# A change to a kernel

A Trainium2 kernel in raw Bass. Each change is traced through the code before it is run; then its result is given, and at the end why.

## The inputs

From the reference program:

~~~python
kernel_name = 'mk_seq_preln_d1_jaxref_r8_4b14d4'
_drawn_inputs = setup_inputs
def setup_inputs(seed: int=0):
    np.random.seed(seed)
    _w = jnp.asarray
    def _L0_attn_setup():
        import jax, jax.numpy as jnp
        import numpy as np
        HEADS = 16
        def _fm(t):
            return jax.nn.elu(t) + 1.0
        key = jax.random.key(seed)
        ks = jax.random.split(key, 9)
        B, N, D = (4, 1024, 128)
        s = 1.0 / np.sqrt(D)
        return {'x': jax.random.normal(ks[0], (B, N, D), dtype=jnp.float32), 'wq': jax.random.normal(ks[1], (D, D), dtype=jnp.float32) * s, 'bq': jnp.zeros((D,), dtype=jnp.float32), 'wk': jax.random.normal(ks[2], (D, D), dtype=jnp.float32) * s, 'bk': jnp.zeros((D,), dtype=jnp.float32), 'wv': jax.random.normal(ks[3], (D, D), dtype=jnp.float32) * s, 'bv': jnp.zeros((D,), dtype=jnp.float32), 'wo': jax.random.normal(ks[4], (D, D), dtype=jnp.float32) * s, 'bo': jnp.zeros((D,), dtype=jnp.float32)}
    _L0_attn_in = _L0_attn_setup()
    def _L0_ffn_setup():
        import jax, jax.numpy as jnp
        import numpy as np
        B, S, D, E, F = (2, 256, 128, 8, 512)
        key = jax.random.key(seed)
        ks = jax.random.split(key, 4)
        return {'hidden_states': jax.random.normal(ks[0], (B, S, D), dtype=jnp.float32), 'Wr': jax.random.normal(ks[1], (D, E), dtype=jnp.float32) * (1.0 / np.sqrt(D)), 'W1': jax.random.normal(ks[2], (E, D, F), dtype=jnp.float32) * (1.0 / np.sqrt(D)), 'b1': jnp.zeros((E, F), dtype=jnp.float32), 'W2': jax.random.normal(ks[3], (E, F, D), dtype=jnp.float32) * (1.0 / np.sqrt(F)), 'b2': jnp.zeros((E, D), dtype=jnp.float32)}
    _L0_ffn_in = _L0_ffn_setup()
    _d = {'L0_attn_x': _L0_attn_in['x'], 'L0_attn_wq': _L0_attn_in['wq'], 'L0_attn_bq': _L0_attn_in['bq'], 'L0_attn_wk': _L0_attn_in['wk'], 'L0_attn_bk': _L0_attn_in['bk'], 'L0_attn_wv': _L0_attn_in['wv'], 'L0_attn_bv': _L0_attn_in['bv'], 'L0_attn_wo': _L0_attn_in['wo'], 'L0_attn_bo': _L0_attn_in['bo'], 'L0_ffn_Wr': _L0_ffn_in['Wr'], 'L0_ffn_W1': _L0_ffn_in['W1'], 'L0_ffn_b1': _L0_ffn_in['b1'], 'L0_ffn_W2': _L0_ffn_in['W2'], 'L0_ffn_b2': _L0_ffn_in['b2']}
    _x0 = _d['L0_attn_x']
    _d['L0_attn_x'] = jax.random.normal(jax.random.fold_in(jax.random.key(seed), 1), (4, 512, 128), dtype=_x0.dtype)
    del _x0
    return _d
def setup_inputs(seed=0):
    import zlib
    import numpy as np
    out = dict(_drawn_inputs(seed))
    spreads = {'L0_attn_bq': (0.0, 2.0),
     'L0_attn_bk': (0.0, 2.0),
     'L0_attn_bv': (0.0, 0.1),
     'L0_attn_bo': (0.0, 0.1),
     'L0_ffn_b1': (0.0, 0.314),
     'L0_ffn_b2': (0.0, 0.1)}
    factors = {}
    for name, (base, spread) in spreads.items():
        noise = np.random.default_rng([zlib.crc32(name.encode()), seed]).standard_normal(out[name].shape)
        drawn = base * np.exp(spread * noise) if base else spread * noise
        out[name] = jnp.asarray(drawn.astype(out[name].dtype))
    for name, factor in factors.items():
        out[name] = (out[name] * factor).astype(out[name].dtype)
    return out
~~~

## The kernel

This version passes the check below. Parts that the changes do not touch are left out, as marked.

~~~python
from contextlib import ExitStack
import concourse.bass as bass
from concourse import mybir
F32 = mybir.dt.float32
F16 = mybir.dt.float16
BF16 = mybir.dt.bfloat16
I32 = mybir.dt.int32
U32 = mybir.dt.uint32
ALU = mybir.AluOpType
ACT = mybir.ActivationFunctionType
AX_X = mybir.AxisListType.X
P = 128
HEADS = 16
LN_EPS = 1e-5
DEN_EPS = 1e-6
WARM_START = (8, 3)
WARM_LAST = (2, 9, 2, 11, 4)
def preln_linear_attention_moe(nc, x, wcat, bias, W1, b1, W2, b2, out):
    B, N, D = x.shape
    E, _, F = W1.shape
    assert D == P and N % P == 0 and F % P == 0
    J = N // P
    T = B * J
    TOK = B * N
    HD = D // HEADS
    FC = F // P
    SLOT_TILES = T + E - 1
    AHEAD = (1, 2, J)
    BEHIND = (1, 2, J)
    def sure(blocks):
        return -(-(blocks * P - E * (P - 1)) // P)
    EARLY = sure((B - 1) * J)
    LATE = SLOT_TILES - EARLY
    MIDDLE = sure((B - 1) * J + BEHIND[-2]) - EARLY
    RING = 4
    W1_RING = EARLY
    HB_ACT = 3
    W1_ACT = 3
    GROUP = 4
    H_RING = 4
    SHIFTED, SCALE, PROB, NUMBER = D, D + 1, D + 2, D + 3
    ROW = D + 4
    REGION = 2 * TOK
    REGION_SHIFT = 12
    DE = D + E
    ND = D + HEADS
    VW = E + ND
    CNT = J * E
    SKIP = 2 * TOK
    WQ, WK, WR, WV, WO, WOR, BO = 0, D, 2 * D, 2 * D + E, 3 * D + E, 4 * D + E, 4 * D + 2 * E
    QUAD = 32
    BANK = 512
    NEAREST = 1.5 * 2 ** 23
    LV = max(len(AHEAD), len(BEHIND))
    SEG = LV * E - 1
    assert REGION == 1 << REGION_SHIFT and REGION >= TOK + P and E & (E - 1) == 0
    with ExitStack() as ctx:
        def sb(name, shape, dt=F32):
            return ctx.enter_context(nc.sbuf_tensor(name, shape, dt))
        def sem(name):
            return ctx.enter_context(nc.semaphore(name))
        rows_dram = nc.dram_tensor("routed_rows", [(E + 1) * REGION, ROW], F32, kind="Internal").ap()
# ... lines 63 to 81 left out
        before = sb("before", [P, P], F16)
# ... lines 83 to 89 left out
        tile_no = sb("tile_no", [P, LATE, SEG])
# ... lines 91 to 143 left out
        count_b = sb("count_b", [P, len(BEHIND) * E])
        width_b = sb("width_b", [P, len(BEHIND) * E])
        incl_b = sb("incl_b", [P, len(BEHIND) * E])
        past_b = sb("past_b", [P, LATE, len(BEHIND) * E - 1])
        step_b = sb("step_b", [P, 2, len(BEHIND) * E - 1])
        stepped_b = sb("stepped_b", [P, 2, LATE, len(BEHIND) * E - 1])
        stepped_c = sb("stepped_c", [P, MIDDLE, len(BEHIND) * E - 1])
        stepped_cn = sb("stepped_cn", [P, MIDDLE])
        start_c = sb("start_c", [P, MIDDLE], I32)
        stepped_n = sb("stepped_n", [P, 2, LATE])
        start_own = sb("start_own", [P, LATE], I32)
        last_first = sb("last_first", [P, 1])
        start_b = sb("start_b", [P, LATE], I32)
# ... lines 157 to 160 left out
        slot = sb("slot", [P, SLOT_TILES, ROW])
        hb = sb("hb", [P, H_RING, D])
# ... lines 163 to 165 left out
        psum = ctx.enter_context(nc.psum_tensor("psum", [P, 8 * BANK], F32))
        def bank(i, start=0, size=BANK):
            return psum[:, i * BANK + start:i * BANK + start + size]
# ... lines 169 to 189 left out
        ALONE = (0, SLOT_TILES - 1)
# ... lines 191 to 222 left out
        steps_s, early_ch, late_ch, early_expert, early_start, late_expert, late_start = (
            sem("steps_s"), sem("early_ch"), sem("late_ch"), sem("early_expert"), sem("early_start"), sem("late_expert"),
            sem("late_start"))
        slot_in = [sem(f"slot_in{i}") for i in range(SLOT_TILES)]
        y_out = sem("y_out")
        h_s, tT_mm, tT_s, w1_s, w1a_s = sem("h_s"), sem("tT_mm"), sem("tT_s"), sem("w1_s"), sem("w1a_s")
        ha_s, exp_ch, middle_start = sem("ha_s"), sem("exp_ch"), sem("middle_start")
        half_mm, hid_mm, hid_s, y_mm, xb_s, y_s = sem("half_mm"), sem("hid_mm"), sem("hid_s"), sem("y_mm"), sem("xb_s"), sem("y_s")
        block = ctx.enter_context(nc.Block())
        x_v = x.rearrange("b (p j) d -> b p j d", j=J)
        out_flat = out.rearrange("b n d -> (b n) d")
        xs = slice(0, D)
        def part_of(b, j):
            return min(g for g, end in enumerate(parts_of[b]) if end > j)
        def tiles(b):
            return slice(b * J, (b + 1) * J)
        def tile_values(engine, table, top, cols=slice(None)):
            return nc.values_load_multi_w_load_instructions(
                table[0:1, cols], engines=[engine], min_val=0, max_val=top,
                skip_runtime_bounds_check_because="sums of counts of tokens and tiles, which the shapes bound")[1]
        def late_values(engine, i):
            g = i - EARLY
            return tile_values(engine, expert_b, E - 1, slice(g, min(g + GROUP, LATE)))
        def late_group(i):
            return EARLY <= i < SLOT_TILES and (i - EARLY) % GROUP == 0
        @block.sync
        def _(sp):
            sp.dma_start(x_sb[:, 0:J // 2, :], x_v[0][:, 0:J // 2, :]).then_inc(x0_in[0], 16)
            sp.dma_start(bias_in[:], bias).then_inc(bias_in_s, 16)
            for b in range(1, B):
                sp.dma_start(x_sb[:, tiles(b), :], x_v[b]).then_inc(x_in[b], 16)
            sp.dma_start(b1_sb[:], b1).then_inc(b1_in, 16)
            for h in range(2):
                es = slice(h * E // 2, (h + 1) * E // 2)
                sp.dma_start(w1_sb[:, es, :], W1[es].rearrange("e d f -> d e f")).then_inc(w1_in, 16)
            for c in range(FC):
                sp.dma_start(w2_sb[c][:], W2[:, c * P:(c + 1) * P, :].rearrange("e p d -> p e d")).then_inc(w2_in, 16)
            sp.dma_start(b2_sb[:], b2.rearrange("e d -> (e d)").partition_broadcast(P)).then_inc(b2_in, 16)
            sp.wait_ge(number_s, 2)
            sp.dma_start(rows_dram.rearrange("(r n) c -> r n c", n=REGION)[0:E, REGION - P:, :].rearrange("r p c -> p r c"),
                         pad_rows[:].unsqueeze(1).broadcast_to([P, E, ROW])).then_inc(pads_out, 16)
            def rows_there(b, ends, i):
                low = EARLY if b == B - 1 else 0
                for g, end in enumerate(ends):
                    begin = ends[g - 1] if g else 0
                    first_tile = max(low, sure(b * J + begin)) if g else low
                    if i == first_tile:
                        sp.wait_ge(rows_out[b][g], 16 * (end - begin))
            sp.wait_ge(early_start, 1)
            at = tile_values(mybir.EngineType.SP, start_a, (E + 1) * REGION - P)
            for b in range(B - 2):
                sp.wait_ge(rows_out[b][0], 16 * J)
            for i in range(EARLY):
                rows_there(B - 2, AHEAD, i)
                sp.dma_start(slot[:, i, :], rows_dram[bass.ds(at[i], P), :]).then_inc(slot_in[i], 16)
            def load(i, at):
                rows_there(B - 1, BEHIND, i)
                sp.dma_start(slot[:, i, :], rows_dram[bass.ds(at, P), :]).then_inc(slot_in[i], 16)
            sp.wait_ge(middle_start, 1)
            at = tile_values(mybir.EngineType.SP, start_c, (E + 1) * REGION - P)
            for i in range(MIDDLE):
                load(EARLY + i, at[i])
            sp.wait_ge(late_start, 1)
            sp.wait_ge(pads_out, 16)
            ends = list(range(MIDDLE, LATE, GROUP)) + [LATE]
            for low, high in zip(ends, ends[1:]):
                at = tile_values(mybir.EngineType.SP, start_b, (E + 1) * REGION - P, slice(low, high))
                for i in range(low, high):
                    load(EARLY + i, at[i - low])
            sp.wait_ge(y_out, 16 * SLOT_TILES)
        @block.gpsimd
        def _(pool):
            n = [0]
            def cleared(ins):
                n[0] += 1
                ins.then_inc(pool_set, 1)
                pool.wait_ge(pool_set, n[0])
            def select(t, pattern, cm, op, fill, base=0):
                return pool.affine_select(out=t, in_=t, compare_op=op, fill=fill, base=base, pattern=pattern,
                                          channel_multiplier=cm)
# ... lines 303 to 324 left out
            def x_logits(b):
                pool.wait_ge(v_s, b + 1)
                pool.tensor_tensor(x_lg[:, tiles(b), :], v_sb[:, tiles(b), 0:E],
                                   sd1[:, tiles(b)].unsqueeze(2).broadcast_to([P, J, E]), ALU.mult).then_inc(xlg_s, 1)
            def ln2(b):
                pool.wait_ge(ve2_s, b + 1)
                pool.tensor_tensor(rows[:, tiles(b), SCALE], ve2[:, tiles(b)], minus_half[:], ALU.pow).then_inc(rs2_s, 1)
            def scatter_rows(b, js):
                pool.wait_ge(slot_at_s, b + 1)
                pool.wait_ge(prob_s, b + 1)
                pool.wait_ge(nm2_s, b + 1)
                for j in js:
                    t = b * J + j
                    pool.indirect_dma_start(
                        out=rows_dram, out_offset=bass.IndirectOffsetOnAxis(ap=slot_at[:, t:t + 1].bitcast(U32), axis=0),
                        in_=rows[:, t, :], in_offset=None, bounds_check=(E + 1) * REGION - 1, oob_is_err=False)\
                        .then_inc(rows_out[b][part_of(b, j)], 16)
            def scatter_output(i):
                pool.wait_ge(y_s, i + 1)
                pool.indirect_dma_start(
                    out=out_flat,
                    out_offset=bass.IndirectOffsetOnAxis(ap=slot[:, i, NUMBER:NUMBER + 1].bitcast(U32), axis=0),
                    in_=slot[:, i, xs], in_offset=None, bounds_check=TOK - 1, oob_is_err=False)\
                    .then_inc(y_out, 16)
            hm = head_mask[:, 0:D].rearrange("p (h e) -> p h e", e=HD)
            hs = head_mask[:, D:ND]
# ... lines 351 to 353 left out
            ln1(1)
            select(hm, [[HD, HEADS], [0, HD]], -1, ALU.is_ge, 0.0, base=HD - 1).then_inc(hmask_s, 1)
            select(hs, [[HD, HEADS]], -1, ALU.is_ge, 0.0, base=HD - 1).then_inc(hmask_s, 1)
            ln1(2)
            ln1(3)
# ... lines 359 to 362 left out
            pool.iota(region[:], pattern=[[0, J], [1, E]], base=1, channel_multiplier=0,
                      allow_small_or_imprecise_dtypes=True).then_inc(region_s, 1)
            x_logits(0)
            pool.wait_ge(dve_const, 3)
# ... lines 367 to 370 left out
            pool.iota(tile_row0[:], pattern=[[P, SLOT_TILES]], base=REGION, channel_multiplier=0,
                      allow_small_or_imprecise_dtypes=True).then_inc(tables_s, 1)
            pool.iota(part_no[:], pattern=[[0, 1]], base=0, channel_multiplier=1,
                      allow_small_or_imprecise_dtypes=True).then_inc(tables_s, 1)
            pool.iota(tile_no[:], pattern=[[1, LATE], [0, SEG]], base=0, channel_multiplier=0,
                      allow_small_or_imprecise_dtypes=True).then_inc(tables_s, 1)
            pool.memset(part16[:], 1.0 / P).then_inc(ones16_s, 1)
            pool.memset(round_a[:], 0.5 / P - 0.5).then_inc(ones16_s, 1)
            cleared(pool.memset(round_b[:], 0.5 - 0.5 / P))
            pool.memset(round_b[:, 0:(len(BEHIND) - 1) * E], 0.5 / P - 0.5).then_inc(ones16_s, 1)
            pool.memset(ones_e[:], 1.0).then_inc(tables_s, 1)
            pool.memset(take_incl[:], 0.0).then_inc(tables_s, 1)
# ... lines 383 to 402 left out
        def _(act):
# ... lines 404 to 410 left out
            def normalise(b, js):
                act.wait_ge(x_in[b] if b else x0_in[1], 16)
                act.wait_ge(nmr1_s, b + 1)
                for t in [b * J + j for j in js]:
                    act.activation(xn[:, t, :], x_sb[:, t, :], ACT.Identity, bias=nmr1[:, t:t + 1],
                                   scale=rs1[:, t:t + 1]).then_inc(xn_s, 1)
            def copy_xnT(b):
                act.wait_ge(xnT_mm, b + 1)
                j0 = 0 if b else J // 2
                act.copy(xnT[:, b * J + j0:(b + 1) * J, :],
                         xnT_ps[:, j0 * P:].rearrange("p (j d) -> p j d", d=P)).then_inc(xnT_s, 1)
            def exp_q(b):
                act.wait_ge(q_mm, b + 1)
                act.activation(e_q[:, b % 2, :], q_ps, ACT.Exp, bias=-1.0).then_inc(eq_s, 1)
            def exp_k(b):
                act.wait_ge(k_mm, b + 1)
                act.activation(e_k[:, b % 2 * J:(b % 2 + 1) * J, :], k_ps.rearrange("p (j d) -> p j d", j=J),
                               ACT.Exp, bias=-1.0).then_inc(ek_s, 1)
            def copy_v(b):
                act.wait_ge(v_mm, b + 1)
                act.copy(v_sb[:, tiles(b), 0:DE], v_ps).then_inc(v_s, 1)
            def copy_scT(b):
                act.wait_ge(scT_mm, b + 1)
                act.copy(scT[:, tiles(b), :], scT_ps.rearrange("p (j d) -> p j d", j=J)).then_inc(scT_s, 1)
            def add_eps(b):
                act.wait_ge(nd_mm, b + 1)
                if b == 0:
                    act.wait_ge(eps_s, 1)
                act.activation(den[:, tiles(b), :], nd_ps[:, :, D:ND], ACT.Identity, bias=den_eps[:]).then_inc(den_s, 1)
# ... lines 440 to 458 left out
            def last_x_logits():
                act.wait_ge(sd1_s, 1)
                act.wait_ge(v_s, B)
                for t in range((B - 1) * J, B * J):
                    act.activation(x_lg[:, t, :], v_sb[:, t, 0:E], ACT.Identity, scale=sd1[:, t:t + 1])\
                        .then_inc(xlg_last, 1)
            def stage_w1(i):
                act.copy(w1_st[:, i, :],
                         w1_sb[:].rearrange("p e f -> p (e f)")[:, bass.ds(expert[i] * F, F)]).then_inc(w1a_s, 1)
            for s in range(1, B - 1):
                normalise(s + 1, range(J))
# ... lines 470 to 491 left out
            for i in range(W1_ACT):
                stage_w1(i)
            def normal_rows(i):
                act.wait_ge(slot_in[i], 16)
                act.activation(hb[:, i % H_RING, :], slot[:, i, xs], ACT.Identity, bias=slot[:, i, SHIFTED:SHIFTED + 1],
                               scale=slot[:, i, SCALE:SCALE + 1]).then_inc(ha_s, 1)
            def copy_tT(i):
                act.wait_ge(tT_mm, i + 1)
                act.copy(tT[:, i % RING, :], tT_ps[i % 2][:, 0:P]).then_inc(tT_s, 1)
            def gelu(i):
                for c in range(FC):
                    src = hid2_ps if i in ALONE and c >= FC // 2 else hid_ps[i % 2]
                    if i in ALONE and c == 0:
                        act.wait_ge(half_mm, 1 + ALONE.index(i))
                    elif c == (FC // 2 if i in ALONE else 0):
                        act.wait_ge(hid_mm, i + 1)
                    act.activation(hid[:, i % 2, c, :], src[:, c * P:(c + 1) * P], ACT.Gelu,
                                   bias=b1_sb[:, bass.ds(expert[i] * FC + c, 1)]).then_inc(hid_s, 1)
            act.wait_ge(b1_in, 16)
            normal_rows(0)
            normal_rows(1)
            copy_tT(0)
            act.wait_ge(lms_s, B - 1)
            act.activation(ex[:, tiles(B - 1), :], lms[:, tiles(B - 1), :], ACT.Tanh, scale=0.5).then_inc(ex_s, 1)
            copy_tT(1)
            normal_rows(2)
            gelu(0)
            expert += tile_values(mybir.EngineType.Activation, expert_a, E - 1, slice(W1_ACT, EARLY))
            for i in range(SLOT_TILES):
                if i + 2 < SLOT_TILES:
                    copy_tT(i + 2)
                if i + 1 == EARLY:
                    act.wait_ge(late_expert, 1)
                if late_group(i + 1):
                    expert += late_values(mybir.EngineType.Activation, i + 1)
                if i + 1 < SLOT_TILES:
                    gelu(i + 1)
        @block.vector
        def _(dve):
# ... lines 531 to 553 left out
                def step(ins):
                    c[0] += 1
                    ins.then_inc(bias_ch, 1)
                    dve.wait_ge(bias_ch, c[0])
# ... lines 558 to 569 left out
                def step(ins):
                    c[0] += 1
                    ins.then_inc(bo_ch, 1)
                    dve.wait_ge(bo_ch, c[0])
# ... lines 574 to 580 left out
            def feature_q(b):
                dve.wait_ge(eq_s, b + 1)
                dve.scalar_tensor_tensor(out=qT[:, b, :], in0=e_q[:, b % 2, :], scalar=1.0, in1=q_ps, op0=ALU.min,
                                         op1=ALU.max).then_inc(q_s, 1)
            def feature_k(b):
                dve.wait_ge(ek_s, b + 1)
                dve.scalar_tensor_tensor(out=k_sb[:, tiles(b), :], in0=e_k[:, b % 2 * J:(b % 2 + 1) * J, :], scalar=1.0,
                                         in1=k_ps.rearrange("p (j d) -> p j d", j=J), op0=ALU.min, op1=ALU.max)\
                    .then_inc(k_s, 1)
            def head_blocks(b):
                dve.wait_ge(ks_mm, b + 1)
                if b == 0:
                    dve.wait_ge(hmask_s, 2)
                dve.tensor_tensor(kvd[:, b, :], ks_ps, head_mask[:], ALU.mult).then_inc(kvd_s, 1)
            def inverse(b):
                dve.wait_ge(den_s, b + 1)
                dve.reciprocal(zed[:, tiles(b), :], den[:, tiles(b), :]).then_inc(zed_s, 1)
            def attend(b):
                dve.wait_ge(zed_s, b + 1)
                dve.tensor_tensor(sc[:, tiles(b), :].rearrange("p j (h e) -> p j h e", e=HD),
                                  nd_ps[:, :, 0:D].rearrange("p j (h e) -> p j h e", e=HD),
                                  zed[:, tiles(b), :].unsqueeze(3).broadcast_to([P, J, HEADS, HD]), ALU.mult)\
                    .then_inc(sc_s, 1)
            def residual(b):
                dve.wait_ge(att_mm, b + 1)
                dve.tensor_tensor(rows[:, tiles(b), xs], att_ps[:, :, xs], x_sb[:, tiles(b), :], ALU.add)\
                    .then_inc(x1_s, 1)
                dve.wait_ge(xlg_last if b == B - 1 else xlg_s, J if b == B - 1 else b + 1)
                dve.tensor_tensor(lg[:, tiles(b), :], att_ps[:, :, D:DE], x_lg[:, tiles(b), :], ALU.add)\
                    .then_inc(lg_s, 1)
            def moments2(b):
                dve.wait_ge(x1_s, b + 1)
                for t in range(b * J, (b + 1) * J):
                    dve.bn_stats(st2[:, t, :], rows[:, t, xs]).then_inc(st2_s, 1)
                for t in range(b * J, (b + 1) * J):
                    dve.wait_ge(st2_s, t + 1)
                    dve.bn_aggr(rows[:, t, SHIFTED:SHIFTED + 2], st2[:, t, :]).then_inc(mv2_s, 1)
                dve.wait_ge(mv2_s, J * (b + 1))
                dve.tensor_scalar(ve2[:, tiles(b)], rows[:, tiles(b), SCALE], LN_EPS, None, ALU.add).then_inc(ve2_s, 1)
            def route(b):
                ts = tiles(b)
                dve.wait_ge(lg_s, b + 1)
                dve.tensor_reduce(lmax[:, ts], lg[:, ts, :], AX_X, ALU.max).then_inc(lmax_s, 1)
                dve.wait_ge(lmax_s, b + 1)
                dve.tensor_tensor(lm[:, ts, :], lg[:, ts, :], lmax[:, ts].unsqueeze(2).broadcast_to([P, J, E]),
                                  ALU.subtract).then_inc(lm_s, 1)
            def first_best(b):
                ts = tiles(b)
                dve.wait_ge(lm_s, b + 1)
                if b == 0:
                    dve.wait_ge(region_s, 1)
                dve.scalar_tensor_tensor(out=pick[:, ts, :], in0=lm[:, ts, :], scalar=0.0, in1=region[:],
                                         op0=ALU.is_equal, op1=ALU.mult).then_inc(pick_s, 1)
                dve.wait_ge(pick_s, b + 1)
                dve.tensor_reduce(first[:, ts], pick[:, ts, :], AX_X, ALU.max).then_inc(first_s, 1)
            def choose(b):
                ts = tiles(b)
                dve.wait_ge(first_s, b + 1)
                dve.tensor_tensor(onehot[:, ts, :], region[:], first[:, ts].unsqueeze(2).broadcast_to([P, J, E]),
                                  ALU.is_equal).then_inc(onehot_s, 1)
            def totals(b):
                ts = tiles(b)
                dve.wait_ge(onehot_s, b + 1)
                with nc.allow_low_precision(reason="counts up to the tiles of a batch"):
                    dve.tensor_reduce(total[:, b, :], onehot[:, ts, :].rearrange("p j e -> p e j"), AX_X, ALU.add)\
                        .then_inc(total_s, 1)
            def scaled_logits(b):
                ts = tiles(b)
                dve.wait_ge(rs2_s, b + 1)
                dve.wait_ge(lm_s, b + 1)
                dve.tensor_tensor(lms[:, ts, :], lm[:, ts, :], rows[:, ts, SCALE:SCALE + 1].broadcast_to([P, J, E]),
                                  ALU.mult).then_inc(lms_s, 1)
            def shifts(b):
                ts = tiles(b)
                dve.wait_ge(rs2_s, b + 1)
                dve.scalar_tensor_tensor(out=rows[:, ts, SHIFTED], in0=rows[:, ts, SHIFTED], scalar=-1.0,
                                         in1=rows[:, ts, SCALE], op0=ALU.mult, op1=ALU.mult).then_inc(nm2_s, 1)
            def top_probability(b):
                if b == 0:
                    dve.wait_ge(exsum_s, J)
                else:
                    dve.wait_ge(ex_s, b)
                    dve.tensor_reduce(exsum[:, tiles(b)], ex[:, tiles(b), :], AX_X, ALU.add).then_inc(exsum_s, 1)
                    dve.wait_ge(exsum_s, J + b)
                dve.reciprocal(rows[:, tiles(b), PROB], exsum[:, tiles(b)]).then_inc(prob_s, 1)
# ... lines 666 to 675 left out
            def last_slots_and_probability():
                b = B - 1
                ts = tiles(b)
                dve.wait_ge(rk_mm, B)
                dve.tensor_tensor(rk_m[:, ts, :], rk_ps[b].rearrange("p (j e) -> p j e", j=J),
                                  onehot[:, ts, :], ALU.mult).then_inc(rkm_s, 1)
                dve.wait_ge(ex_s, b)
                dve.tensor_scalar(ex[:, ts, :], ex[:, ts, :], -1.0, 1.0, ALU.mult, ALU.add).then_inc(exp_ch, 1)
                dve.wait_ge(rkm_s, B)
                dve.tensor_reduce(rank[:, ts], rk_m[:, ts, :], AX_X, ALU.add).then_inc(rank_s, 1)
                dve.wait_ge(exp_ch, 1)
                dve.reciprocal(ex[:, ts, :], ex[:, ts, :]).then_inc(exp_ch, 1)
                dve.wait_ge(rank_s, B)
                dve.scalar_tensor_tensor(out=slot_at[:, ts], in0=first[:, ts], scalar=float(REGION), in1=rank[:, ts],
                                         op0=ALU.mult, op1=ALU.add).then_inc(slot_at_s, 1)
                dve.wait_ge(exp_ch, 2)
                dve.tensor_scalar(ex[:, ts, :], ex[:, ts, :], 2.0, -1.0, ALU.mult, ALU.add).then_inc(exp_ch, 1)
                shifts(b)
                dve.wait_ge(exp_ch, 3)
                dve.tensor_reduce(exsum[:, ts], ex[:, ts, :], AX_X, ALU.add).then_inc(exsum_s, 1)
                dve.wait_ge(exsum_s, J + b)
                dve.reciprocal(rows[:, ts, PROB], exsum[:, ts]).then_inc(prob_s, 1)
            moments1(0)
            def variance(b):
                dve.wait_ge(mv1_s, J * (b + 1))
                dve.tensor_scalar(ve1[:, tiles(b)], mv1[:, tiles(b), 1], LN_EPS, None, ALU.add).then_inc(ve1_s, 1)
            def normalise(b):
                dve.wait_ge(rs1_s, b + 1)
                for t in range(b * J, b * J + J // 2):
                    dve.tensor_scalar(xn[:, t, :], x_sb[:, t, :], mv1[:, t, 0:1], rs1[:, t:t + 1], ALU.subtract,
                                      ALU.mult).then_inc(xnv_s, 1)
# ... lines 707 to 760 left out
            def early_step(ins):
                c[0] += 1
                return ins.then_inc(early_ch, 1)
            def early(n):
                dve.wait_ge(early_ch, n)
            SA = len(AHEAD) * E
# ... lines 767 to 791 left out
            early(10)
            dve.tensor_tensor(start_a[:], stepped_an[:], tile_row0[:, 0:EARLY], ALU.add).then_inc(early_start, 1)
            early_step(dve.tensor_reduce(level_b[:, 0:E], take_part[:].rearrange("p (l e) -> p e l", e=E), AX_X, ALU.add))
            dve.wait_ge(early_start, 1)
# ... lines 796 to 801 left out
            expert = list(tile_values(mybir.EngineType.DVE, expert_a, E - 1))
            def stage_w1(i):
                if i >= W1_RING:
                    dve.wait_ge(hid_mm, i - W1_RING + 1)
                dve.tensor_copy(w1_st[:, i % W1_RING, :],
                                w1_sb[:].rearrange("p e f -> p (e f)")[:, bass.ds(expert[i] * F, F)]).then_inc(w1_s, 1)
            dve.wait_ge(w1_in, 32)
            for i in range(W1_ACT, EARLY):
                stage_w1(i)
            residual(B - 1)
            moments2(B - 1)
            route(B - 1)
            first_best(B - 1)
            choose(B - 1)
            scaled_logits(B - 1)
            last_slots_and_probability()
            def normal_rows(i):
                dve.wait_ge(slot_in[i], 16)
                if i >= H_RING:
                    dve.wait_ge(tT_mm, i - H_RING + 1)
                dve.tensor_scalar(hb[:, i % H_RING, :], slot[:, i, xs], slot[:, i, SCALE:SCALE + 1],
                                  slot[:, i, SHIFTED:SHIFTED + 1], ALU.mult, ALU.add).then_inc(h_s, 1)
            def add_bias(i):
                dve.scalar_tensor_tensor(out=slot[:, i, xs], in0=b2_sb[:, bass.ds(expert[i] * D, D)],
                                         scalar=slot[:, i, PROB:PROB + 1], in1=slot[:, i, xs],
                                         op0=ALU.mult, op1=ALU.add).then_inc(xb_s, 1)
                if i >= EARLY:
                    at = slot[:, i, NUMBER:NUMBER + 1].bitcast(I32)
                    dve.tensor_tensor(at, at, skip_row[:, i - EARLY:i - EARLY + 1], ALU.max)
            def output_rows(i):
                dve.wait_ge(y_mm, i + 1)
                dve.wait_ge(xb_s, i + 1)
                dve.scalar_tensor_tensor(out=slot[:, i, xs], in0=y_ps[i % 2][:, 0:D], scalar=slot[:, i, PROB:PROB + 1],
                                         in1=slot[:, i, xs], op0=ALU.mult, op1=ALU.add).then_inc(y_s, 1)
            for i in range(HB_ACT, EARLY):
                normal_rows(i)
            n = [0]
            def late_step(ins):
                n[0] += 1
                ins.then_inc(late_ch, 1)
            def late(k):
                dve.wait_ge(late_ch, k)
            SB = len(BEHIND) * E
            late_step(dve.tensor_scalar(level_b[:, E:], cnt_b_ps[:, 0:SB], NEAREST, -NEAREST, ALU.add, ALU.add))
            late_step(dve.tensor_copy(count_b[:], cnt_b_ps[:, SB:2 * SB]))
            late(1)
            late_step(dve.tensor_tensor(width_b[:], level_b[:, E:], level_b[:, 0:SB], ALU.subtract))
            late_step(dve.tensor_tensor(step_b[:, 0, :], level_b[:, 1:SB], level_b[:, E:E + SB - 1], ALU.subtract))
            late(3)
            late_step(dve.tensor_tensor_scan(incl_b[:], ones_e[:, 0:SB], width_b[:], 0.0, ALU.mult, ALU.add))
            late_step(dve.tensor_tensor(step_b[:, 1, :], cnt_b_ps[:, SB + 1:2 * SB], count_b[:, 0:SB - 1], ALU.subtract))
            late(5)
            late_step(dve.tensor_tensor(past_b[:], tile_no[:, :, 0:SB - 1],
                                        incl_b[:, 0:SB - 1].unsqueeze(1).broadcast_to([P, LATE, SB - 1]), ALU.is_ge))
            late(6)
            late_step(dve.scalar_tensor_tensor(out=step_b[:], in0=step_b[:], scalar=float(P),
                                               in1=past_steps[:, :, 0:SB - 1], op0=ALU.mult, op1=ALU.add))
            late(8)
            late_step(dve.tensor_tensor(stepped_c[:], past_b[:, 0:MIDDLE, :],
                                        step_b[:, 0:1, :].broadcast_to([P, MIDDLE, SB - 1]), ALU.mult))
            late_step(dve.tensor_scalar(last_first[:], count_b[:, 0:1], float(P), float(REGION - P) - 0.5 * (P - 1),
                                        ALU.mult, ALU.add))
            late(9)
            late_step(dve.tensor_reduce(stepped_cn[:], stepped_c[:], AX_X, ALU.add))
            dve.wait_ge(b2_in, 16)
            add_bias(0)
            late(11)
            dve.scalar_tensor_tensor(out=start_c[:], in0=stepped_cn[:], scalar=take_rows[:],
                                     in1=tile_row0[:, 0:MIDDLE], op0=ALU.add, op1=ALU.add).then_inc(middle_start, 1)
            output_rows(0)
            late_step(dve.tensor_tensor(stepped_b[:], past_b[:].unsqueeze(1).broadcast_to([P, 2, LATE, SB - 1]),
                                        step_b[:].unsqueeze(2).broadcast_to([P, 2, LATE, SB - 1]), ALU.mult))
            late(12)
            late_step(dve.tensor_reduce(stepped_n[:], stepped_b[:], AX_X, ALU.add))
            add_bias(1)
            late(13)
            late_step(dve.scalar_tensor_tensor(out=start_own[:], in0=stepped_n[:, 0, :], scalar=take_rows[:],
                                               in1=tile_row0[:, 0:LATE], op0=ALU.add, op1=ALU.add))
            late(14)
            dve.scalar_tensor_tensor(out=start_b[:], in0=stepped_n[:, 1, :], scalar=last_first[:],
                                     in1=start_own[:], op0=ALU.add, op1=ALU.min).then_inc(late_start, 1)
            dve.tensor_scalar(expert_b[:], start_own[:], REGION_SHIFT, E - 1, ALU.logical_shift_right,
                              ALU.bitwise_and).then_inc(late_expert, 1)
            output_rows(1)
            dve.wait_ge(late_start, 1)
            late_step(dve.tensor_tensor(again[:], start_b[:], start_own[:], ALU.subtract))
            dve.wait_ge(late_expert, 1)
            late(15)
            late_step(dve.tensor_scalar(skip_row[:], again[:], part_no[:], float(-SKIP), ALU.add, ALU.mult))
            late(16)
            for i in range(SLOT_TILES):
                if i >= 2:
                    output_rows(i)
                t = i + H_RING
                if EARLY <= t < SLOT_TILES:
                    normal_rows(t)
                if late_group(i + W1_RING):
                    expert += late_values(mybir.EngineType.DVE, i + W1_RING)
                if i + W1_RING < SLOT_TILES:
                    stage_w1(i + W1_RING)
                if 2 <= i + 1 < SLOT_TILES and i + 1 >= 2:
                    add_bias(i + 1)
        @block.tensor
        def _(pe):
            def normalised_T(b):
                if b == 0:
                    pe.wait_ge(ident_s, 1)
# ... lines 909 to 934 left out
            def product_q(b):
# ... lines 936 to 942 left out
                if b == 0:
# ... lines 944 to 947 left out
                    pe.matmul(q_ps[:, J // 2 * P:], w_sb[:, WQ:WQ + D],
                              xnT[:, J // 2:J, :].rearrange("p j d -> p (j d)"), start=False, stop=True).then_inc(q_mm, 1)
                    return
                pe.wait_ge(xnT_s, b + 1)
                pe.matmul(q_ps, w_sb[:, WQ:WQ + D], xnT[:, tiles(b), :].rearrange("p j d -> p (j d)"),
                          start=False, stop=True).then_inc(q_mm, 1)
            def product_k(b, js=range(J)):
                if js[0] == 0:
# ... lines 956 to 989 left out
            def scores_T(b):
                pe.wait_ge(sc_s, b + 1)
                if b >= 1:
                    pe.wait_ge(x1_s, b)
                    pe.wait_ge(lg_s, b)
                for j in range(J):
                    last = pe.transpose(scT_ps[:, j * P:(j + 1) * P], sc[:, b * J + j, :], ident[:])
                last.then_inc(scT_mm, 1)
# ... lines 998 to 1006 left out
            def rank_sums(b):
                if b == 0:
                    pe.wait_ge(before_s, 1)
                    pe.wait_ge(ones16_s, 4)
                else:
                    pe.wait_ge(rkm_s, b)
                if b < B - 2:
                    pe.wait_ge(sc_s, b + 2)
                pe.wait_ge(onehot_s, b + 1)
                if b:
                    pe.wait_ge(total_s, b)
                if b == B - 1:
                    pe.wait_ge(early_ch, 1)
                t0 = b * J
                rk = rk_ps[b]
                pe.matmul(rk, before[:], onehot[:, tiles(b), :].rearrange("p j e -> p (j e)"), start=True, stop=False)
                for a in range(b):
                    pe.matmul(rk.rearrange("p (j e) -> p j e", e=E), ones16[:],
                              total[:, a:a + 1, :].broadcast_to([P, J, E]), start=False, stop=False)
                for j in range(J - 1):
                    last = pe.matmul(rk[:, (j + 1) * E:].rearrange("p (j e) -> p j e", e=E), ones16[:],
                                     onehot[:, t0 + j:t0 + j + 1, :].broadcast_to([P, J - 1 - j, E]), start=False,
                                     stop=j == J - 2)
                if b == B - 2:
                    last = counts(b, cnt_a_ps, round_a, AHEAD)
                if b == B - 1:
                    last = counts(b, cnt_b_ps, round_b, BEHIND + BEHIND[-1:] * len(BEHIND))
                last.then_inc(rk_mm, 1)
# ... lines 1035 to 1045 left out
            def keep_warm(n, dst):
                for _ in range(n):
                    pe.matmul(dst, ones_bf[:, 0:P], ones_bf[:], start=True, stop=True)
# ... lines 1049 to 1093 left out
            keep_warm(WARM_LAST[3], warm2_ps)
            def slots_T(i):
                if i >= 2:
                    pe.wait_ge(tT_s, i - 1)
                if i < HB_ACT:
                    pe.wait_ge(ha_s, i + 1)
                else:
                    pe.wait_ge(h_s, i - HB_ACT + 1)
                pe.transpose(tT_ps[i % 2][:, 0:P], hb[:, i % H_RING, :], ident[:]).then_inc(tT_mm, 1)
            def hidden(i):
                pe.wait_ge(tT_s, i + 1)
                if i == 0:
                    pe.wait_ge(x1_s, B)
                    pe.wait_ge(lg_s, B)
                if i < W1_ACT:
                    pe.wait_ge(w1a_s, i + 1)
                else:
                    pe.wait_ge(w1_s, i - W1_ACT + 1)
                if i >= 2:
                    pe.wait_ge(hid_s, (i - 1) * FC)
                for c in range(FC):
                    dst = hid2_ps if i in ALONE and c >= FC // 2 else hid_ps[i % 2]
                    last = pe.matmul(dst[:, c * P:(c + 1) * P], w1_st[:, i % W1_RING, c * P:(c + 1) * P],
                                     tT[:, i % RING, :], start=True, stop=True)
                    if i in ALONE and c == FC // 2 - 1:
                        last.then_inc(half_mm, 1)
                last.then_inc(hid_mm, 1)
            def down(i):
                if i == 0:
                    pe.wait_ge(w2_in, 16 * FC)
                if i not in ALONE:
                    pe.wait_ge(hid_s, (i + 1) * FC)
                if i >= 2:
                    pe.wait_ge(y_s, i - 1)
                for c in range(FC):
                    if i in ALONE and c % (FC // 2) == 0:
                        pe.wait_ge(hid_s, i * FC + c + FC // 2)
                    last = pe.matmul(y_ps[i % 2][:, 0:D], hid[:, i % 2, c, :],
                                     w2_sb[c][:].rearrange("p e d -> p (e d)")[:, bass.ds(expert[i] * D, D)],
                                     start=c == 0, stop=c == FC - 1)
                last.then_inc(y_mm, 1)
            slots_T(0)
            keep_warm(WARM_LAST[4], warm2_ps)
            rank_sums(B - 1)
            slots_T(1)
            hidden(0)
            for i in range(SLOT_TILES):
                late_rows = i + 2 in (EARLY, EARLY + 1)
                if i + 2 < SLOT_TILES and not late_rows:
                    slots_T(i + 2)
                if i + 1 < SLOT_TILES:
                    hidden(i + 1)
                if late_rows:
                    slots_T(i + 2)
                if i == EARLY:
                    pe.wait_ge(late_expert, 1)
                if late_group(i):
                    expert += late_values(mybir.EngineType.PE, i)
                down(i)
_INS = ['L0_attn_x', 'L0_attn_wq', 'L0_attn_bq', 'L0_attn_wk', 'L0_attn_bk', 'L0_attn_wv', 'L0_attn_bv', 'L0_attn_wo',
        'L0_attn_bo', 'L0_ffn_Wr', 'L0_ffn_W1', 'L0_ffn_b1', 'L0_ffn_W2', 'L0_ffn_b2']
def layout(inputs):
    import numpy as _np
    x, wq, bq, wk, bk, wv, bv, wo, bo, Wr, W1, b1, W2, b2 = [_np.ascontiguousarray(inputs[name]) for name in _INS]
    E, F = b1.shape
# ... lines 1159 to 1168 left out
def kernel(**inputs):
# ... lines 1170 to 1174 left out
    for name, a in layout(inputs).items():
        arrays[f"in_{name}_dram"] = a
        args.append(nc.dram_tensor(f"in_{name}_dram", a.shape, _mybir.dt.from_np(a.dtype), kind="ExternalInput").ap())
    shape = inputs['L0_attn_x'].shape
    args.append(nc.dram_tensor("out_0_dram", shape, _mybir.dt.float32, kind="ExternalOutput").ap())
# ... lines 1180 to 1183 left out
~~~

## The check

Each version is built for the chip and then run in the instruction-level simulator with its race detector on. The run must end, and the outputs must be finite and agree with the reference within bounds. A version can fail by a data race, a semaphore race, a deadlock, NaN or inf, wrong values, a read of memory that it has not written, or a refusal by the build. The simulator fills memory that was never written with NaN and refuses most reads of bytes that still belong to an earlier tile. The race detector takes semaphore waits and drains, with what follows from them, as order. Queue order serves between TensorE's matmuls and transposes, except in the row-tile case below; on another engine it does not order a compute instruction's write after an earlier compute instruction's read, whatever the distance. It also counts as data races, when nothing orders them, two engines on one PSUM bank and 32-partition quadrant, reads included; two matmuls from different row tiles of one tiling mode into one bank and quadrant; and two Pool instructions in which different Q7 cores both read or both write the same 16 partitions, the cores being counted from each operand's start partition. A wait on an engine's compute instruction covers its earlier compute instructions. Most reads of SBUF or PSUM bytes last written under another tensor's name are refused, padding included.

## Change 1, to the kernel above

~~~diff
--- before.py
+++ after.py
@@ -14,7 +14,7 @@
 LN_EPS = 1e-5
 DEN_EPS = 1e-6
 WARM_START = (8, 3)
-WARM_LAST = (2, 9, 2, 11, 4)
+WARM_LAST = (2, 9, 2, 11, 2)
 def preln_linear_attention_moe(nc, x, wcat, bias, W1, b1, W2, b2, out):
     B, N, D = x.shape
     E, _, F = W1.shape
@@ -34,7 +34,7 @@
     MIDDLE = sure((B - 1) * J + BEHIND[-2]) - EARLY
     RING = 4
     W1_RING = EARLY
-    HB_ACT = 3
+    HB_ACT = 2
     W1_ACT = 3
     GROUP = 4
     H_RING = 4
@@ -147,6 +147,8 @@
         past_b = sb("past_b", [P, LATE, len(BEHIND) * E - 1])
         step_b = sb("step_b", [P, 2, len(BEHIND) * E - 1])
         stepped_b = sb("stepped_b", [P, 2, LATE, len(BEHIND) * E - 1])
+        past_c = sb("past_c", [P, MIDDLE, len(BEHIND) * E - 1])
+        expert_c = sb("expert_c", [P, MIDDLE], I32)
         stepped_c = sb("stepped_c", [P, MIDDLE, len(BEHIND) * E - 1])
         stepped_cn = sb("stepped_cn", [P, MIDDLE])
         start_c = sb("start_c", [P, MIDDLE], I32)
@@ -226,7 +228,7 @@
         slot_in = [sem(f"slot_in{i}") for i in range(SLOT_TILES)]
         y_out = sem("y_out")
         h_s, tT_mm, tT_s, w1_s, w1a_s = sem("h_s"), sem("tT_mm"), sem("tT_s"), sem("w1_s"), sem("w1a_s")
-        ha_s, exp_ch, middle_start = sem("ha_s"), sem("exp_ch"), sem("middle_start")
+        ha_s, exp_ch, middle_start, middle_expert = sem("ha_s"), sem("exp_ch"), sem("middle_start"), sem("middle_expert")
         half_mm, hid_mm, hid_s, y_mm, xb_s, y_s = sem("half_mm"), sem("hid_mm"), sem("hid_s"), sem("y_mm"), sem("xb_s"), sem("y_s")
         block = ctx.enter_context(nc.Block())
         x_v = x.rearrange("b (p j) d -> b p j d", j=J)
@@ -242,9 +244,18 @@
                 skip_runtime_bounds_check_because="sums of counts of tokens and tiles, which the shapes bound")[1]
         def late_values(engine, i):
             g = i - EARLY
+            if g == 0:
+                return tile_values(engine, expert_c, E - 1)
             return tile_values(engine, expert_b, E - 1, slice(g, min(g + GROUP, LATE)))
+        def slots_order(i):
+            if i == EARLY - 2:
+                return ()
+            if i == EARLY - 1:
+                return (i + 1, i + 2)
+            return (i + 2,) if i + 2 < SLOT_TILES else ()
         def late_group(i):
-            return EARLY <= i < SLOT_TILES and (i - EARLY) % GROUP == 0
+            g = i - EARLY - MIDDLE
+            return i == EARLY or 0 <= g < LATE - MIDDLE and g % GROUP == 0
         @block.sync
         def _(sp):
             sp.dma_start(x_sb[:, 0:J // 2, :], x_v[0][:, 0:J // 2, :]).then_inc(x0_in[0], 16)
@@ -341,6 +352,7 @@
                         .then_inc(rows_out[b][part_of(b, j)], 16)
             def scatter_output(i):
                 pool.wait_ge(y_s, i + 1)
+                pool.wait_ge(xb_s, i + 1)
                 pool.indirect_dma_start(
                     out=out_flat,
                     out_offset=bass.IndirectOffsetOnAxis(ap=slot[:, i, NUMBER:NUMBER + 1].bitcast(U32), axis=0),
@@ -511,16 +523,17 @@
             normal_rows(0)
             normal_rows(1)
             copy_tT(0)
+            copy_tT(1)
             act.wait_ge(lms_s, B - 1)
             act.activation(ex[:, tiles(B - 1), :], lms[:, tiles(B - 1), :], ACT.Tanh, scale=0.5).then_inc(ex_s, 1)
-            copy_tT(1)
-            normal_rows(2)
             gelu(0)
             expert += tile_values(mybir.EngineType.Activation, expert_a, E - 1, slice(W1_ACT, EARLY))
             for i in range(SLOT_TILES):
-                if i + 2 < SLOT_TILES:
-                    copy_tT(i + 2)
+                for t in slots_order(i):
+                    copy_tT(t)
                 if i + 1 == EARLY:
+                    act.wait_ge(middle_expert, 1)
+                if i + 1 == EARLY + MIDDLE:
                     act.wait_ge(late_expert, 1)
                 if late_group(i + 1):
                     expert += late_values(mybir.EngineType.Activation, i + 1)
@@ -805,6 +818,12 @@
                     dve.wait_ge(hid_mm, i - W1_RING + 1)
                 dve.tensor_copy(w1_st[:, i % W1_RING, :],
                                 w1_sb[:].rearrange("p e f -> p (e f)")[:, bass.ds(expert[i] * F, F)]).then_inc(w1_s, 1)
+            def normal_rows(i):
+                dve.wait_ge(slot_in[i], 16)
+                if i >= H_RING:
+                    dve.wait_ge(tT_mm, i - H_RING + 1)
+                dve.tensor_scalar(hb[:, i % H_RING, :], slot[:, i, xs], slot[:, i, SCALE:SCALE + 1],
+                                  slot[:, i, SHIFTED:SHIFTED + 1], ALU.mult, ALU.add).then_inc(h_s, 1)
             dve.wait_ge(w1_in, 32)
             for i in range(W1_ACT, EARLY):
                 stage_w1(i)
@@ -814,27 +833,24 @@
             first_best(B - 1)
             choose(B - 1)
             scaled_logits(B - 1)
+            normal_rows(HB_ACT)
             last_slots_and_probability()
-            def normal_rows(i):
-                dve.wait_ge(slot_in[i], 16)
-                if i >= H_RING:
-                    dve.wait_ge(tT_mm, i - H_RING + 1)
-                dve.tensor_scalar(hb[:, i % H_RING, :], slot[:, i, xs], slot[:, i, SCALE:SCALE + 1],
-                                  slot[:, i, SHIFTED:SHIFTED + 1], ALU.mult, ALU.add).then_inc(h_s, 1)
-            def add_bias(i):
+            def add_bias(i, biased=True):
+                if not biased:
+                    dve.wait_ge(y_s, i + 1)
                 dve.scalar_tensor_tensor(out=slot[:, i, xs], in0=b2_sb[:, bass.ds(expert[i] * D, D)],
                                          scalar=slot[:, i, PROB:PROB + 1], in1=slot[:, i, xs],
                                          op0=ALU.mult, op1=ALU.add).then_inc(xb_s, 1)
                 if i >= EARLY:
                     at = slot[:, i, NUMBER:NUMBER + 1].bitcast(I32)
                     dve.tensor_tensor(at, at, skip_row[:, i - EARLY:i - EARLY + 1], ALU.max)
-            def output_rows(i):
+            def output_rows(i, biased=True):
                 dve.wait_ge(y_mm, i + 1)
-                dve.wait_ge(xb_s, i + 1)
+                if biased:
+                    dve.wait_ge(xb_s, i + 1)
                 dve.scalar_tensor_tensor(out=slot[:, i, xs], in0=y_ps[i % 2][:, 0:D], scalar=slot[:, i, PROB:PROB + 1],
                                          in1=slot[:, i, xs], op0=ALU.mult, op1=ALU.add).then_inc(y_s, 1)
-            for i in range(HB_ACT, EARLY):
-                normal_rows(i)
+            normal_rows(HB_ACT + 1)
             n = [0]
             def late_step(ins):
                 n[0] += 1
@@ -850,15 +866,15 @@
             late(3)
             late_step(dve.tensor_tensor_scan(incl_b[:], ones_e[:, 0:SB], width_b[:], 0.0, ALU.mult, ALU.add))
             late_step(dve.tensor_tensor(step_b[:, 1, :], cnt_b_ps[:, SB + 1:2 * SB], count_b[:, 0:SB - 1], ALU.subtract))
-            late(5)
-            late_step(dve.tensor_tensor(past_b[:], tile_no[:, :, 0:SB - 1],
-                                        incl_b[:, 0:SB - 1].unsqueeze(1).broadcast_to([P, LATE, SB - 1]), ALU.is_ge))
             late(6)
             late_step(dve.scalar_tensor_tensor(out=step_b[:], in0=step_b[:], scalar=float(P),
                                                in1=past_steps[:, :, 0:SB - 1], op0=ALU.mult, op1=ALU.add))
+            late_step(dve.tensor_tensor(past_c[:], tile_no[:, 0:MIDDLE, 0:SB - 1],
+                                        incl_b[:, 0:SB - 1].unsqueeze(1).broadcast_to([P, MIDDLE, SB - 1]), ALU.is_ge))
+            normal_rows(HB_ACT + 2)
             late(8)
-            late_step(dve.tensor_tensor(stepped_c[:], past_b[:, 0:MIDDLE, :],
-                                        step_b[:, 0:1, :].broadcast_to([P, MIDDLE, SB - 1]), ALU.mult))
+            late_step(dve.tensor_tensor(stepped_c[:], past_c[:], step_b[:, 0:1, :].broadcast_to([P, MIDDLE, SB - 1]),
+                                        ALU.mult))
             late_step(dve.tensor_scalar(last_first[:], count_b[:, 0:1], float(P), float(REGION - P) - 0.5 * (P - 1),
                                         ALU.mult, ALU.add))
             late(9)
@@ -869,37 +885,50 @@
             dve.scalar_tensor_tensor(out=start_c[:], in0=stepped_cn[:], scalar=take_rows[:],
                                      in1=tile_row0[:, 0:MIDDLE], op0=ALU.add, op1=ALU.add).then_inc(middle_start, 1)
             output_rows(0)
+            dve.wait_ge(middle_start, 1)
+            dve.tensor_scalar(expert_c[:], start_c[:], REGION_SHIFT, E - 1, ALU.logical_shift_right,
+                              ALU.bitwise_and).then_inc(middle_expert, 1)
+            late_step(dve.tensor_tensor(past_b[:], tile_no[:, :, 0:SB - 1],
+                                        incl_b[:, 0:SB - 1].unsqueeze(1).broadcast_to([P, LATE, SB - 1]), ALU.is_ge))
+            output_rows(1, biased=False)
+            late(12)
             late_step(dve.tensor_tensor(stepped_b[:], past_b[:].unsqueeze(1).broadcast_to([P, 2, LATE, SB - 1]),
                                         step_b[:].unsqueeze(2).broadcast_to([P, 2, LATE, SB - 1]), ALU.mult))
-            late(12)
+            output_rows(2, biased=False)
+            late(13)
             late_step(dve.tensor_reduce(stepped_n[:], stepped_b[:], AX_X, ALU.add))
-            add_bias(1)
-            late(13)
+            normal_rows(EARLY)
+            late(14)
             late_step(dve.scalar_tensor_tensor(out=start_own[:], in0=stepped_n[:, 0, :], scalar=take_rows[:],
                                                in1=tile_row0[:, 0:LATE], op0=ALU.add, op1=ALU.add))
-            late(14)
+            add_bias(1, biased=False)
+            late(15)
             dve.scalar_tensor_tensor(out=start_b[:], in0=stepped_n[:, 1, :], scalar=last_first[:],
                                      in1=start_own[:], op0=ALU.add, op1=ALU.min).then_inc(late_start, 1)
             dve.tensor_scalar(expert_b[:], start_own[:], REGION_SHIFT, E - 1, ALU.logical_shift_right,
                               ALU.bitwise_and).then_inc(late_expert, 1)
-            output_rows(1)
+            dve.wait_ge(middle_expert, 1)
+            expert += late_values(mybir.EngineType.DVE, EARLY)
+            for i in range(EARLY, EARLY + MIDDLE):
+                stage_w1(i)
+            normal_rows(EARLY + 1)
             dve.wait_ge(late_start, 1)
             late_step(dve.tensor_tensor(again[:], start_b[:], start_own[:], ALU.subtract))
             dve.wait_ge(late_expert, 1)
-            late(15)
+            late(16)
             late_step(dve.tensor_scalar(skip_row[:], again[:], part_no[:], float(-SKIP), ALU.add, ALU.mult))
-            late(16)
+            late(17)
+            add_bias(2, biased=False)
             for i in range(SLOT_TILES):
-                if i >= 2:
+                if i >= 3:
                     output_rows(i)
-                t = i + H_RING
-                if EARLY <= t < SLOT_TILES:
-                    normal_rows(t)
-                if late_group(i + W1_RING):
-                    expert += late_values(mybir.EngineType.DVE, i + W1_RING)
-                if i + W1_RING < SLOT_TILES:
+                if EARLY + MIDDLE <= i + H_RING < SLOT_TILES:
+                    normal_rows(i + H_RING)
+                if EARLY + MIDDLE <= i + W1_RING < SLOT_TILES:
+                    if late_group(i + W1_RING):
+                        expert += late_values(mybir.EngineType.DVE, i + W1_RING)
                     stage_w1(i + W1_RING)
-                if 2 <= i + 1 < SLOT_TILES and i + 1 >= 2:
+                if 3 <= i + 1 < SLOT_TILES:
                     add_bias(i + 1)
         @block.tensor
         def _(pe):
@@ -1134,18 +1163,27 @@
                 last.then_inc(y_mm, 1)
             slots_T(0)
             keep_warm(WARM_LAST[4], warm2_ps)
-            rank_sums(B - 1)
             slots_T(1)
             hidden(0)
+            rank_sums(B - 1)
             for i in range(SLOT_TILES):
-                late_rows = i + 2 in (EARLY, EARLY + 1)
-                if i + 2 < SLOT_TILES and not late_rows:
-                    slots_T(i + 2)
+                rows_late = i in (0, EARLY)
+                if not rows_late and EARLY - 1 != i:
+                    for t in slots_order(i):
+                        slots_T(t)
+                if i == EARLY - 1:
+                    slots_T(EARLY)
+                    down(i)
+                    slots_T(EARLY + 1)
                 if i + 1 < SLOT_TILES:
                     hidden(i + 1)
-                if late_rows:
+                if rows_late:
                     slots_T(i + 2)
+                if i == EARLY - 1:
+                    continue
                 if i == EARLY:
+                    pe.wait_ge(middle_expert, 1)
+                if i == EARLY + MIDDLE:
                     pe.wait_ge(late_expert, 1)
                 if late_group(i):
                     expert += late_values(mybir.EngineType.PE, i)
~~~

### Trace

1. The hunks in order.
   - WARM_LAST[4] goes 4→2 and HB_ACT 3→2.
   - New names: `past_c`, `expert_c` and semaphore `middle_expert`.
   - `late_values` uses `expert_c` for g=0; `late_group` is rebased; `slots_order` is new.
   - Pool `scatter_output` gains an `xb_s` wait.
   - ACT: `copy_tT(1)` is earlier, `normal_rows(2)` goes, the loop follows `slots_order`, and expert waits are split.
   - DVE: `normal_rows` is hoisted and spread out, `past_c` replaces the early `past_b`, the chain is renumbered, bias for tiles 1 and 2 is added after the output, and `stage_w1(5)` and `stage_w1(6)` come early.
   - PE: `rank_sums(B-1)` moves behind `slots_T(1)` and `hidden(0)`; the loop is reordered.

2. Constants: J=4, T=16, SLOT_TILES=23, sure(n)=n-7. So EARLY=5, LATE=18, MIDDLE=7-5=2, W1_RING=5, SB=24.

3. The late chain.
   - Steps: 1 level_b, 2 count_b, 3 width_b, 4 step_b[0], 5 incl_b, 6 step_b[1].
   - `late(6)`, then 7 scaled step_b and 8 past_c (reads 5). `late(8)`, then 9 stepped_c and 10 last_first.
   - `late(9)`, then 11 stepped_cn. `late(11)` precedes start_c.
   - 12 past_b, `late(12)`; 13 stepped_b, `late(13)`; 14 stepped_n, `late(14)`; 15 start_own, `late(15)`.
   - 16 again, `late(16)`; 17 skip_row, `late(17)`.
   - Every reader waits for its producer's number, so the removed `late(5)` is covered by `late(6)`.

4. Are the values in `expert_c` right? It shifts `start_c`, behind `dve.wait_ge(middle_start, 1)`. `start_c` is the sum over past_c*step_b[0], plus take_rows and tile_row0. For tiles 0 and 1 that equals `start_own`. The integer shift/and form matches `expert_b`, and the SBUF operands are legal for VectorE.

5. Expert lists. 5 early values, then `late_group(5)` gives 2 from expert_c. Groups 7, 11, 15 and 19 give expert_b[2:6], [6:10], [10:14] and [14:18]. 5+2+16=23. ACT waits `middle_expert` at i=4 and `late_expert` at i=6; PE waits at i=5 and i=7. DVE waits on both before use. No index is missing.

6. PE order: slots_T 0, 1; hidden 0; rank_sums(3).
   - i=0: hidden 1, slots_T 2, down 0. i=1: slots_T 3, hidden 2, down 1. i=2: slots_T 4, hidden 3, down 2. i=3: hidden 4, down 3.
   - i=4: slots_T 5, down 4, slots_T 6, hidden 5. i=5: hidden 6, slots_T 7, down 5. i=6: slots_T 8, hidden 7, down 6. i=22: down 22 only.
   - ACT copies 0, 1, 2, 3, 4, then 5 and 6 together, then 7. The transposes come in the same order, so `tT_mm` and `tT_s` counts match.

7. Deadlock near the start? DVE `normal_rows(2)` needs slot_in[2]. SP loads it after rows_out[2][1], whose inputs are batch 2 values. Parts of Pool's order are left out. `rank_sums(3)` needs hidden(0), hence `x1_s` and `lg_s` 4 from `residual(3)`, which precedes normal_rows(2), and `tT_s` 1. ACT's tanh needs lms_s, issued by scaled_logits before normal_rows(2); copy_tT(1) needs slots_T(1), now before rank_sums. No cycle.

8. The middle.
   - output_rows(1) needs down(1), hence slots_T(3) with h_s 2: normal_rows(3) is issued.
   - output_rows(2) needs down(2): y_s 1 and slots_T(4) with h_s 3, both given.
   - normal_rows(5) needs slot_in[5]: middle_start and batch 3 rows, both earlier on DVE.
   - slots_T(6) needs h_s 5 = normal_rows(6), behind stage_w1(5) and stage_w1(6) with hid_mm 1 and 2.
   - hidden(5) needs w1_s 3 and hidden(6) needs 4, both present.
   - slots_T(7) needs h_s 6 = normal_rows(7) at DVE i=3, behind y_mm 4 and late_start, neither of which needs slots_T(7). DVE i=4 needs y_mm 5, i.e. down(4), which is issued before. No cycle here.

9. Rings.
   - hb: normal_rows(5) waits tT_mm 2, (6) waits 3, (7) waits 4.
   - tT (4 deep): slots_T(6) follows hidden(4), so tT[2] was read by hidden(2) earlier.
   - hid (2 deep): gelu(6) waits hid_mm 7 and hidden(6) follows down(4). gelu(5) waits 6 and hidden(5) follows down(3).
   - w1_st[0] is rewritten after hid_mm 1.
   - tT_ps: slots_T(6) waits tT_s 5. All closed by counts.

10. Late bias. `output_rows(1, biased=False)` reads slot[1] straight from the DMA. y_mm 2 follows slots_T(1), ha_s 2 and slot_in[1], so both the landing and ACT's read are ordered. For tile 2, y_mm 3 also orders DVE's own earlier read. `add_bias(1)` waits y_s 2 and `add_bias(2)` waits y_s 3. The sum is merely reassociated.
    - Does Pool scatter tile 1 before its bias? `pool.wait_ge(xb_s, i + 1)` stops it.
    - xb_s increments run 0, 1, 2, 3; output_rows(3) waits 4, given by add_bias(3) at i=2.
    - add_bias(0) follows normal_rows(4), whose tT_mm 1 wait covers slot 0.
    - NUMBER is altered only from tile 5, after `late(17)`.

11. PSUM around the moved `rank_sums(3)`. The bank table is left out. Could ACT's gelu(0) read hid_ps[0] or hid2_ps while PE writes rk_ps[3] or cnt_b_ps? In the earlier order DVE read those sums with nothing ordering hidden(0), hidden(1) or the transposes behind the reads. Sharing would have been a collision in that checked version, so the banks differ.

12. `slots_T(1)` now lacks the onehot_s 4 wait that rank_sums gave it, which also covered residual(3)'s reads of att_ps. Does tT_ps[1] share a bank with att_ps? That line is left out. hidden(0) keeps its own x1_s and lg_s waits, so the hidden banks are protected. The batch 2 sums and cnt_a_ps are read before early_start or the rows' scatter, which slot_in[1] implies. The att_ps overlap stays unproven either way.

13. Space: past_c is 184 bytes and expert_c 8 bytes per partition. One more semaphore is added; by the Trainium skill there are 256 per core.

14. Weighing: no printed line shows a fault. The riskiest new access is Pool's read of slot[1] against the postponed add_bias, closed by the `xb_s` wait. The residual doubt is the unseen bank of tT_ps[1]. The forecast is a pass.

Verdict before the run: it passes the check (chance of passing: 82 in 100).

### Result

The version passed the check. It also gave the right result on a Trainium2 chip.

## Why change 1 passed

A near version deadlocked:

~~~text
DeadlockException: Deadlock detected!
simulate(): machine quiescent with 9 timeline(s) still parked — deadlock:
  Core 0: DVE waits for an instruction of its own.
  Core 0: DVE is stuck at I-1817 (TensorScalarPtr, kernel.py:847): xb_s (Sem244) is 1 and must be >= 2. DVE I-1830 (TensorScalarPtr, kernel.py:838) would add 1, but comes 9 instructions after this wait, on the same engine; 21 more instructions would add to it.
  Core 0: PE is stuck at I-3508 (FusedRegOps, just before kernel.py:1155): y_s (Sem245) is 1 and must be >= 2. DVE I-1817 (TensorScalarPtr, kernel.py:847) would add 1, but DVE is stuck at it; 21 more instructions would add to it.
[cut]
~~~

From that version to this one:

~~~diff
--- before.py
+++ after.py
@@ -353,4 +353,5 @@
             def scatter_output(i):
                 pool.wait_ge(y_s, i + 1)
+                pool.wait_ge(xb_s, i + 1)
                 pool.indirect_dma_start(
                     out=out_flat,
@@ -835,5 +836,7 @@
             normal_rows(HB_ACT)
             last_slots_and_probability()
-            def add_bias(i):
+            def add_bias(i, biased=True):
+                if not biased:
+                    dve.wait_ge(y_s, i + 1)
                 dve.scalar_tensor_tensor(out=slot[:, i, xs], in0=b2_sb[:, bass.ds(expert[i] * D, D)],
                                          scalar=slot[:, i, PROB:PROB + 1], in1=slot[:, i, xs],
@@ -842,7 +845,8 @@
                     at = slot[:, i, NUMBER:NUMBER + 1].bitcast(I32)
                     dve.tensor_tensor(at, at, skip_row[:, i - EARLY:i - EARLY + 1], ALU.max)
-            def output_rows(i):
+            def output_rows(i, biased=True):
                 dve.wait_ge(y_mm, i + 1)
-                dve.wait_ge(xb_s, i + 1)
+                if biased:
+                    dve.wait_ge(xb_s, i + 1)
                 dve.scalar_tensor_tensor(out=slot[:, i, xs], in0=y_ps[i % 2][:, 0:D], scalar=slot[:, i, PROB:PROB + 1],
                                          in1=slot[:, i, xs], op0=ALU.mult, op1=ALU.add).then_inc(y_s, 1)
@@ -887,9 +891,9 @@
             late_step(dve.tensor_tensor(past_b[:], tile_no[:, :, 0:SB - 1],
                                         incl_b[:, 0:SB - 1].unsqueeze(1).broadcast_to([P, LATE, SB - 1]), ALU.is_ge))
-            output_rows(1)
+            output_rows(1, biased=False)
             late(12)
             late_step(dve.tensor_tensor(stepped_b[:], past_b[:].unsqueeze(1).broadcast_to([P, 2, LATE, SB - 1]),
                                         step_b[:].unsqueeze(2).broadcast_to([P, 2, LATE, SB - 1]), ALU.mult))
-            output_rows(2)
+            output_rows(2, biased=False)
             late(13)
             late_step(dve.tensor_reduce(stepped_n[:], stepped_b[:], AX_X, ALU.add))
@@ -898,5 +902,5 @@
             late_step(dve.scalar_tensor_tensor(out=start_own[:], in0=stepped_n[:, 0, :], scalar=take_rows[:],
                                                in1=tile_row0[:, 0:LATE], op0=ALU.add, op1=ALU.add))
-            add_bias(1)
+            add_bias(1, biased=False)
             late(15)
             dve.scalar_tensor_tensor(out=start_b[:], in0=stepped_n[:, 1, :], scalar=last_first[:],
@@ -915,4 +919,5 @@
             late_step(dve.tensor_scalar(skip_row[:], again[:], part_no[:], float(-SKIP), ALU.add, ALU.mult))
             late(17)
+            add_bias(2, biased=False)
             for i in range(SLOT_TILES):
                 if i >= 3:
@@ -924,5 +929,5 @@
                         expert += late_values(mybir.EngineType.DVE, i + W1_RING)
                     stage_w1(i + W1_RING)
-                if 2 <= i + 1 < SLOT_TILES and i + 1 >= 2:
+                if 3 <= i + 1 < SLOT_TILES:
                     add_bias(i + 1)
         @block.tensor
~~~

The change moves `output_rows(1)` and `output_rows(2)` ahead of their biases. That holds because `output_rows(i, biased=False)` skips `dve.wait_ge(xb_s, i + 1)`, while `add_bias(i, biased=False)` waits `y_s` at `i + 1`. Each tile then gets the product first and the bias second, as two ordered in-place updates. `pool.wait_ge(xb_s, i + 1)` keeps the scatter behind the bias, since `y_s` alone no longer implies it. `xb_s` and `y_s` still rise once per tile, in tile order.

The near version kept the wait. Its message puts DVE at I-1817 with `xb_s` 1 where 2 is needed, and the increment at I-1830, later on the same engine: `output_rows(1)` in front of `add_bias(1)`. An in-order engine cannot reach the second. PE follows, parked on `y_s` 1 where 2 is needed, which fits `down(3)` and its `pe.wait_ge(y_s, i - 1)`. `output_rows(2)` had the same inversion, with its bias only inside the final loop (not run). The deciding rule, an in-order queue that stops at its own later increment, comes from the code and the message. Dropping only the Pool wait would leave the scatter's read unordered with the bias write (not run).

The trace in hindsight. The forecast was right. Step 10 decided it: it tied the skipped `xb_s` wait to the `y_s` wait in `add_bias` and to Pool's added wait, and it counted `xb_s` up to the 4 that `output_rows(3)` needs. Step 8 closed the wider cycles. Step 12 rested on left-out bank lines and left the `att_ps` overlap open; the pass settles that the checker met no conflict there. Step 11 inferred separate banks from the earlier checked order, and step 7 leaned on partly unseen Pool order; the run found no cycle.

To carry over. When an in-place update is moved ahead of another on the same engine, check that its wait is not for an increment issued later on that engine, and that the final consumer waits for whichever update now comes last.
